# A change to a kernel

A Trainium2 kernel in raw Bass. Each change is traced through the code before it is run; then its result is given, and at the end why.

## The inputs

From the reference program:

~~~python
kernel_name = 'mk_gnn_resnorm_d2_gnn_r32_673f43'
_drawn_inputs = setup_inputs
def setup_inputs(seed: int=0):
    np.random.seed(seed)
    _w = jnp.asarray
    def _rec_inputs():
        import jax
        import jax.numpy as jnp
        _gk = jax.random.key(seed)
        x = 0.5001 + 0.2887 * jax.random.normal(jax.random.fold_in(_gk, 1), (3125, 128), jnp.float32)
        _s = jax.random.randint(jax.random.fold_in(_gk, 2), (50000,), 0, 3125, jnp.int32)
        _d = jax.random.randint(jax.random.fold_in(_gk, 3), (50000,), 0, 3125, jnp.int32)
        _loop = jnp.arange(3125, dtype=jnp.int32)
        src = jnp.concatenate([_s, _d, _loop])
        dst = jnp.concatenate([_d, _s, _loop])
        _o = jnp.argsort(dst, stable=True)
        src = src[_o]
        dst = dst[_o]
        edge_type_9 = jax.random.randint(jax.random.fold_in(_gk, 12), (103125,), 0, 9, jnp.int32)
        return (x, src, dst, edge_type_9)
    x, src, dst, edge_type_9 = _rec_inputs()
    def _L0_gnn_setup():
        import jax, jax.numpy as jnp
        import numpy as np
        N_NODES = 50000
        HIDDEN = 128
        N_REL = 9
        N_LAYERS = 3
        N_EDGES = 18750
        key = jax.random.key(seed)
        k1, k2, k3, k4, k5 = jax.random.split(key, 5)
        edge_index = jax.random.randint(k1, (2, N_EDGES), 0, N_NODES, dtype=jnp.int64 if jax.config.jax_enable_x64 else jnp.int32)
        edge_type = jax.random.randint(k2, (N_EDGES,), 0, N_REL, dtype=edge_index.dtype)
        embeddings = jax.random.uniform(k3, (N_NODES, HIDDEN), dtype=jnp.float32)
        weights = jax.random.uniform(k4, (N_LAYERS, N_REL, HIDDEN, HIDDEN), dtype=jnp.float32)
        biases = jax.random.uniform(k5, (N_LAYERS, N_REL, HIDDEN), dtype=jnp.float32)
        return {'edge_index': edge_index, 'edge_type': edge_type, 'embeddings': embeddings, 'weights': weights, 'biases': biases}
    _L0_gnn_all = _L0_gnn_setup()
    _L0_gnn_in = {k: v for k, v in _L0_gnn_all.items() if k in ('weights', 'biases')}
    del _L0_gnn_all
    def _L1_gnn_setup():
        import jax, jax.numpy as jnp
        import numpy as np
        N_NODES = 1250
        N_EDGES = 20000
        D_FEAT = 128
        key = jax.random.key(seed)
        k1, k2, k3, k4 = jax.random.split(key, 4)
        x = jax.random.normal(k1, (N_NODES, D_FEAT), dtype=jnp.float32)
        beta = jax.random.uniform(k2, (1,), dtype=jnp.float32)
        row = jax.random.randint(k3, (N_EDGES,), 0, N_NODES)
        col = (row + 1 + jax.random.randint(k4, (N_EDGES,), 0, N_NODES - 1)) % N_NODES
        edge_index = jnp.stack([row, col]).astype(jnp.int64)
        return {'x': x, 'beta': beta, 'edge_index': edge_index}
    _L1_gnn_all = _L1_gnn_setup()
    _L1_gnn_in = {k: v for k, v in _L1_gnn_all.items() if k in ('beta',)}
    del _L1_gnn_all
    return {'x': x, 'src': src, 'dst': dst, 'edge_type_9': edge_type_9, 'L0_gnn_weights': _L0_gnn_in['weights'], 'L0_gnn_biases': _L0_gnn_in['biases'], 'L1_gnn_beta': _L1_gnn_in['beta']}
def setup_inputs(seed=0):
    import zlib
    import numpy as np
    out = dict(_drawn_inputs(seed))
    spreads = {}
    factors = {}
    for name, (base, spread) in spreads.items():
        noise = np.random.default_rng([zlib.crc32(name.encode()), seed]).standard_normal(out[name].shape)
        drawn = base * np.exp(spread * noise) if base else spread * noise
        out[name] = jnp.asarray(drawn.astype(out[name].dtype))
    for name, factor in factors.items():
        out[name] = (out[name] * factor).astype(out[name].dtype)
    return out
~~~

## The kernel

This version passes the check below. Parts that the changes do not touch are left out, as marked.

~~~python
from contextlib import ExitStack
import concourse.bass as bass
from concourse import mybir
F32 = mybir.dt.float32
BF16 = mybir.dt.bfloat16
I32 = mybir.dt.int32
I16 = mybir.dt.int16
ALU = mybir.AluOpType
ACT = mybir.ActivationFunctionType
AX = mybir.AxisListType
P = 128
U = 8
HALF = 4
G = 2
RING = 24
BIG = 1.0e30
EPS = 1e-05
NO_ROW = 999
def gnn_program(nc, x, src, dst, edge_type, weights, biases, beta, out):
    N, D = x.shape
    E = src.shape[0]
    L, R = weights.shape[0], weights.shape[1]
    NB = -(-N // P)
    NP = NB * P
    LAST = N - (NB - 1) * P
    RF = R * D
    ET = -(-E // (P * U)) * U
    FULL = E // ET
    REST = E - FULL * ET
    assert D == P and FULL == P - 1 and G == 2
    NK = NB + 1
    PAD_ROW = NB * P
    GP = G * P
    NT = -(-(E + NB * (GP - 1)) // GP * G // U) * U
    NG = NT // G
    TW = NT + RING
    SLACK = P * ET - E
    assert (E + NB * (GP - 1)) // GP * G <= NT and NT + G * -(-SLACK // GP) <= TW
    SG = RING // G
    LEAD = NG % SG
    assert LEAD > 5 and RING % HALF == 0 and LEAD * G % HALF == 0
    PAYS = 4
    HL = 2 * D + 4
    G3 = 3 * D
    XC = RF // G3
    XB = 5
    XU = 5
    assert NB % XU == 0 and RF % G3 == 0
    table = nc.dram_tensor("sorted_edges", (P * TW, PAYS), I32, kind="Internal").ap()
    xt = nc.dram_tensor("x_of_type", (R * NP, D), F32, kind="Internal").ap()
    yt = nc.dram_tensor("attended_rows", (NP, HL), F32, kind="Internal").ap()
    with ExitStack() as ctx:
        def sb(name, shape, dt=F32):
            return ctx.enter_context(nc.sbuf_tensor(name, shape, dt))
        def sem(name):
            return ctx.enter_context(nc.semaphore(name))
        nodes = sb("nodes", [P, NB, D])
        wsb = sb("wsb", [P, L * R, D])
        bias = sb("bias", [P, L * RF])
        hT = sb("hT", [P, NP])
        ident = sb("ident", [P, P])
        identb = sb("identb", [P, P], BF16)
        zerob = sb("zerob", [P, 512], BF16)
        iota_r = sb("iota_r", [P, P])
        srt = sb("srt", [P, TW, PAYS], I32)
        rowf = sb("rowf", [P, TW])
        blk = sb("blk", [P, TW])
        blki = sb("blki", [P, TW], I32)
        betab = sb("betab", [P, 1])
        idx = sb("idx", [P, RING], I32)
        oh = sb("oh", [P, U, P])
        sm = sb("sm", [P, 12, NK])
        smi = sb("smi", [P, 2, NK], I32)
        REGION = 27 * 1024
        region = sb("region", [P, REGION])
        used = [0]
        def part(words, dt=F32):
            a = region[:, used[0]:used[0] + words]
            used[0] += words
            assert used[0] <= REGION, used[0]
            return a if dt == F32 else a.bitcast(dt)
# ... lines 82 to 88 left out
        tmp, tmpi = blk[:, 0:ET], blki[:, 0:ET]
        srci, dsti, typei = (hT[:, n * ET:(n + 1) * ET].bitcast(I32) for n in range(3))
        used[0] = 0
        grow = part(U * D).rearrange("p (u d) -> p u d", u=U)
# ... lines 93 to 95 left out
        gat = part(RING * HL).rearrange("p (u w) -> p u w", u=RING)
        rows = part(NB * HL).rearrange("p (b w) -> p b w", b=NB)
        acc = part(NB * (D + 1)).rearrange("p (b w) -> p b w", b=NB)
        gt = part(2 * GP).rearrange("p (s w) -> p s w", s=2)
        yb = part(2 * P).rearrange("p (s w) -> p s w", s=2)
        neg = part(GP, BF16).rearrange("p (s w) -> p s w", s=2)
        pr = part(2 * GP).rearrange("p (s w) -> p s w", s=2)
        pt = part(2 * GP).rearrange("p (s w) -> p s w", s=2)
        nmn = part(4)
        nold = part(4)
        scl = part(4)
        tmx = part(4)
        fin = part(NB * D).rearrange("p (b w) -> p b w", b=NB)
# ... lines 109 to 112 left out
        nm = sb("nm", [P, NB])
        ps = ctx.enter_context(nc.psum_tensor("ps", [P, 8, 512], F32))
        agg = ps[:, 0:7, :].rearrange("p k n -> p (k n)")
        s_edges = sem("s_edges")
        s_const = sem("s_const")
        s_pool = sem("s_pool")
        s_d = sem("s_d")
        s_a = sem("s_a")
# ... lines 121 to 129 left out
        s_idx = sem("s_idx")
        s_g = [sem(f"s_g{u}") for u in range(RING)]
# ... lines 132 to 134 left out
        s_tr = sem("s_tr")
        s_gt = sem("s_gt")
        s_ny = sem("s_ny")
        s_sc = sem("s_sc")
        s_mx = sem("s_mx")
        s_nm = sem("s_nm")
        s_no = sem("s_no")
        s_up = sem("s_up")
        s_ex = sem("s_ex")
        s_pt = sem("s_pt")
        s_pc = sem("s_pc")
        s_pv = sem("s_pv")
        s_ac = sem("s_ac")
        s_out = sem("s_out")
        marks = {}
        block = ctx.enter_context(nc.Block())
        def reg_wait(eng, s, value):
            eng.wait_ge(s, value)
            eng.nop(nofuse=True)
        @block.vector
        def _(dve):
            steps = [0]
            def step(ins, mark=None):
                steps[0] += 1
                ins.then_inc(s_d, 1)
                dve.wait_ge(s_d, steps[0])
                if mark:
                    marks[mark] = steps[0]
            dve.sem_inc(s_used, U)
            dve.sem_inc(s_pv, SG)
# ... lines 165 to 219 left out
            with dve.Fori(0, ET // U - 1) as i:
                for h in range(2):
# ... lines 222 to 224 left out
                    nc_.tensor_copy(sring[:, h * HALF:(h + 1) * HALF, :],
                                    pay[:, bass.ds(i * U + (U + h * HALF), HALF), :]).then_inc(s_sidx, 1)
            dve.wait_ge(s_pool, 8)
            step(nc_.memset(blk[:, :], 0.0))
            for b in range(NB - 1):
                step(nc_.scalar_tensor_tensor(out=blk[:, :], in0=rowf[:, :], scalar=te[:, b:b + 1],
                                              in1=blk[:, :], op0=ALU.is_ge, op1=ALU.add))
            step(nc_.tensor_copy(blki[:, :], blk[:, :]), "blocks")
            dve.wait_ge(s_srt, 16)
            step(nc_.tensor_copy(rowf[:, :], srt[:, :, 2]))
            def put_idx(word, lo, h):
                nc_.tensor_copy(idx[:, h * HALF:(h + 1) * HALF],
                                srt[:, bass.ds(lo, HALF), word]).then_inc(s_idx, 1)
# ... lines 238 to 281 left out
            def layer_norm(z, y):
                for b in range(NB):
                    ins = nc_.bn_stats(stats[:, b, :], z[:, b, :])
                step(ins)
                for b in range(NB):
                    ins = nc_.bn_aggr(mv[:, b, :], stats[:, b, :])
                step(ins)
                step(nc_.tensor_scalar(mv[:, :, 1], mv[:, :, 1], EPS, None, ALU.add), f"var{len(roots)}")
                roots.append(0)
                dve.wait_ge(s_a, len(roots))
                step(nc_.reciprocal(mv[:, :, 1], mv[:, :, 1]))
                for b in range(NB):
                    ins = nc_.tensor_scalar(y(b), z[:, b, :], mv[:, b, 0:1], mv[:, b, 1:2],
                                            ALU.subtract, ALU.mult)
                step(ins)
# ... lines 297 to 318 left out
            step(nc_.tensor_tensor(nm[:, :], ss, rt, ALU.mult))
            step(nc_.tensor_tensor(nm[:, :], nm[:, :], rt, ALU.mult))
            step(nc_.tensor_scalar(nm[:, :], nm[:, :], betab[:, 0:1], -1.0, ALU.mult, ALU.mult))
            step(nc_.tensor_copy(acc, rows[:, :, D:2 * D + 1]))
# ... lines 323 to 330 left out
            def attend_step(k, j, on):
                later = k is not j
                if 0 in on:
                    s = j % 2
                    b = dve.value_load(blki[0:1, bass.ds(k * G, 1)], min_val=0, max_val=NB - 1)
                    if later or j >= 2:
                        reg_wait(dve, s_sc, k - 1)
                    for t in range(G):
                        nc_.tensor_scalar(neg[:, s, t * P:(t + 1) * P], iota_r[:, :],
                                          rowf[:, bass.ds(k * G + t, 1)], -BIG,
                                          ALU.not_equal, ALU.mult).then_inc(s_ny, 1)
                    nc_.tensor_copy(yb[:, s, :], hT[:, bass.ds(b * P, P)]).then_inc(s_ny, 1)
                if 1 in on:
                    s = (j - 1) % 2
                    v = k - 1
                    b = dve.value_load(blki[0:1, bass.ds(v * G, 1)], min_val=0, max_val=NB - 1)
                    if later or j >= 3:
                        dve.wait_ge(s_ex, v * 2 - 2)
                    if later or j >= 2:
                        reg_wait(dve, s_up, v)
                    nc_.tensor_copy(nold[:, s:s + 1], nm[:, bass.ds(b, 1)]).then_inc(s_no, 1)
                    dve.wait_ge(s_sc, v + 1)
                    nc_.tensor_reduce(tmx[:, s:s + 1], ps[:, 2 + s, 0:GP], AX.X, ALU.max).then_inc(s_mx, 1)
                    dve.wait_ge(s_no, v + 1)
                    dve.wait_ge(s_mx, v + 1)
                    nc_.scalar_tensor_tensor(out=nmn[:, s:s + 1], in0=tmx[:, s:s + 1], scalar=-1.0,
                                             in1=nold[:, s:s + 1], op0=ALU.mult,
                                             op1=ALU.min).then_inc(s_nm, 1)
                    reg_wait(dve, s_nm, v + 1)
                    nc_.tensor_copy(nm[:, bass.ds(b, 1)], nmn[:, s:s + 1]).then_inc(s_up, 1)
                if 5 in on:
                    v = k - 5
                    b = dve.value_load(blki[0:1, bass.ds(v * G, 1)], min_val=0, max_val=NB - 1)
                    dve.wait_ge(s_pv, v + (SG + 1))
                    if later or j >= 6:
                        reg_wait(dve, s_ac, v)
                    a = acc.rearrange("p b w -> p (b w)")[:, bass.ds(b * (D + 1), D + 1)]
                    nc_.scalar_tensor_tensor(out=a, in0=a, scalar=scl[:, (j - 5) % 4:(j - 5) % 4 + 1],
                                             in1=ps[:, 6 + (j - 5) % 2, 0:D + 1],
                                             op0=ALU.mult, op1=ALU.add).then_inc(s_ac, 1)
                if 0 in on and j % 2 == 1:
                    q = j // 2 + 4
                    if later or q * HALF >= RING:
                        reg_wait(dve, s_tr, k + (2 * (4 - RING // HALF) + 1))
                    put_idx(1, k * G + (4 * HALF - G), q % (RING // HALF))
            for k in range(LEAD):
                attend_step(k, k, [t for t in (0, 1, 5) if k >= t])
            with dve.Fori(0, NG // SG) as i:
                for j in range(LEAD, LEAD + SG):
                    attend_step(i * SG + j, j, [0, 1, 5])
            for k in range(NG, NG + 5):
                attend_step(k, k - NG + LEAD + 2 * SG, [t for t in (1, 5) if k - t < NG])
            dve.wait_ge(s_ac, NG)
            den = sm[:, 11, 0:NB]
            step(nc_.reciprocal(den, acc[:, :, D]))
            for b in range(NB):
                ins = nc_.scalar_tensor_tensor(out=fin[:, b, :], in0=acc[:, b, 0:D], scalar=den[:, b:b + 1],
                                               in1=rows[:, b, D:2 * D], op0=ALU.mult, op1=ALU.add)
# ... lines 389 to 427 left out
        def _(pool):
# ... lines 429 to 432 left out
            nc_.iota(iota_r[:, :], pattern=[[1, P]], base=0, channel_multiplier=0,
                     allow_small_or_imprecise_dtypes=True).then_inc(s_pool, 1)
            nc_.iota(rowf[:, :], pattern=[[1, TW]], base=0, channel_multiplier=0,
                     allow_small_or_imprecise_dtypes=True).then_inc(s_pool, 1)
            pool.wait_ge(s_pool, 5)
            nc_.affine_select(out=ident[:, :], in_=ident[:, :], compare_op=ALU.not_equal, fill=1.0, base=0,
# ... lines 439 to 441 left out
            pool.wait_ge(s_pool, 7)
            nc_.tensor_copy(identb[:, :], ident[:, :]).then_inc(s_pool, 1)
            pool.wait_ge(s_fill, 16)
            with pool.Fori(0, ET // U) as i:
# ... lines 446 to 451 left out
            def gather(source, to, slot):
                pool.indirect_dma_start(
                    out=to[:, slot, :], out_offset=None, in_=source,
                    in_offset=bass.IndirectOffsetOnAxis(ap=idx[:, slot:slot + 1], axis=0),
                ).then_inc(s_g[slot], 16)
            for l in range(L):
                for u in range(XU):
                    pool.wait_ge(s_xd[u], 16 * (NB // XU) * (l + 1))
                with pool.Fori(0, NT // U) as i:
                    for u in range(U):
# ... lines 462 to 464 left out
                        gather(xt, grow, u)
            pool.wait_ge(s_yt, 16)
            Q0 = LEAD * G // HALF
            for q in range(Q0):
                pool.wait_ge(s_idx, L * (NT // HALF + 2) + q + 1)
                pool.wait_ge(s_pv, 2 * q + 2)
                for u in range(HALF):
                    gather(yt, gat, (q * HALF + u) % RING)
            with pool.Fori(0, NG // SG) as i:
                for q in range(Q0, Q0 + RING // HALF):
                    pool.wait_ge(s_idx, i * (RING // HALF) + (L * (NT // HALF + 2) + q + 1))
                    reg_wait(pool, s_pv, i * SG + (2 * q + 2))
# ... lines 477 to 479 left out
        def _(pe):
# ... lines 481 to 484 left out
            def turn(source):
                for b in range(NB):
                    mm = pe.transpose(ps[:, b // 4, (b % 4) * P:(b % 4 + 1) * P], source(b), ident[:, :])
                    if b % 4 == 3 or b == NB - 1:
                        mm.then_inc(s_t, 1)
# ... lines 490 to 492 left out
            for l in range(L):
# ... lines 494 to 507 left out
                with pe.Fori(0, NT // U) as i:
                    for u in range(U):
                        if u % G == 0:
                            b = pe.value_load(blki[0:1, bass.ds(i * U + u, 1)], min_val=0, max_val=NB - 1)
                        pe.wait_ge(s_g[u], i * 16 + 16 * (NT // U * l + 1))
                        pe.wait_ge(s_oh, i * U + (NT * l + u + 1))
                        pe.matmul(agg[:, bass.ds(b * P, P)], grow[:, u, :], oh[:, u, :], start=False,
                                  stop=False, skip_group_check=True).then_inc(s_used, 1)
            pe.wait_ge(s_d, marks["sums"])
            turn(lambda b: hT[:, b * P:(b + 1) * P])
# ... lines 518 to 520 left out
            def attend_step(k, j, on):
                later = k is not j
                if 0 in on:
                    for t in range(G):
                        slot, turns = (j * G + t) % RING, j * G // RING
                        base = 16 * (NT // U * L) if slot < U else 0
                        if later:
                            pe.wait_ge(s_g[slot], loop * 16 + (base + 16 * turns + 16))
                        else:
                            pe.wait_ge(s_g[slot], base + 16 * turns + 16)
                    if later or j >= 2:
                        pe.wait_ge(s_gt, k - 1)
                    for t in range(G):
                        mm = pe.transpose(ps[:, j % 2, t * P:(t + 1) * P], gat[:, (j * G + t) % RING, 0:D],
                                          ident[:, :])
                    mm.then_inc(s_tr, 1)
                if 1 in on:
                    v, s = k - 1, (j - 1) % 2
                    pe.wait_ge(s_gt, v + 1)
                    pe.wait_ge(s_ny, v * (G + 1) + (G + 1))
                    if later or j >= 3:
                        pe.wait_ge(s_ex, v * 2 - 2)
                    pe.matmul(ps[:, 2 + s, 0:GP], yb[:, s, :], gt[:, s, :], start=True, stop=False)
                    for t in range(G):
                        mm = pe.matmul(ps[:, 2 + s, t * P:(t + 1) * P], neg[:, s, t * P:(t + 1) * P],
                                       identb[:, :], start=False, stop=(t == G - 1))
                    mm.then_inc(s_sc, 1)
                if 3 in on:
                    v, s = k - 3, (j - 3) % 2
                    pe.wait_ge(s_ex, v * 2 + 1)
                    if later or j >= 5:
                        pe.wait_ge(s_pc, v - 1)
                    for t in range(G):
                        mm = pe.transpose(ps[:, 4 + s, t * P:(t + 1) * P], pr[:, s, t * P:(t + 1) * P],
                                          ident[:, :])
                    mm.then_inc(s_pt, 1)
                if 4 in on:
                    v, s = k - 4, (j - 4) % 2
                    pe.wait_ge(s_pc, v + 1)
                    if later or j >= 6:
                        pe.wait_ge(s_ac, v - 1)
                    for t in range(G):
                        mm = pe.matmul(ps[:, 6 + s, 0:D + 1], pt[:, s, t * P:(t + 1) * P],
                                       gat[:, ((j - 4) * G + t) % RING, D:2 * D + 1],
                                       start=(t == 0), stop=(t == G - 1))
                    mm.then_inc(s_pv, 1)
            for k in range(LEAD):
                attend_step(k, k, [t for t in (0, 1, 3, 4) if k >= t])
            with pe.Fori(0, NG // SG) as loop:
                for j in range(LEAD, LEAD + SG):
                    attend_step(loop * SG + j, j, [0, 1, 3, 4])
            for k in range(NG, NG + 4):
                attend_step(k, k - NG + LEAD + 2 * SG, [t for t in (1, 3, 4) if k - t < NG])
        @block.scalar
        def _(act):
# ... lines 576 to 586 left out
            def attend_step(k, j, on):
                later = k is not j
                if 0 in on:
                    s = j % 2
                    act.wait_ge(s_tr, k + 1)
                    if later or j >= 2:
                        act.wait_ge(s_sc, k - 1)
                    act.activation(gt[:, s, :], ps[:, s, 0:GP], ACT.Copy).then_inc(s_gt, 1)
                if 2 in on:
                    v, s = k - 2, (j - 2) % 2
                    act.wait_ge(s_nm, v + 1)
                    if later or j >= 4:
                        act.wait_ge(s_pt, v - 1)
                    act.activation(pr[:, s, :], ps[:, 2 + s, 0:GP], ACT.Exp,
                                   bias=nmn[:, s:s + 1]).then_inc(s_ex, 1)
                    if later or j >= 6:
                        act.wait_ge(s_ac, v - 3)
                    act.activation(scl[:, (j - 2) % 4:(j - 2) % 4 + 1], nold[:, s:s + 1], ACT.Exp,
                                   bias=nmn[:, s:s + 1], scale=-1.0).then_inc(s_ex, 1)
                if 3 in on:
                    v, s = k - 3, (j - 3) % 2
                    act.wait_ge(s_pt, v + 1)
                    if later or j >= 5:
                        act.wait_ge(s_pv, v + (SG - 1))
                    act.activation(pt[:, s, :], ps[:, 4 + s, 0:GP], ACT.Copy).then_inc(s_pc, 1)
            for k in range(LEAD):
                attend_step(k, k, [t for t in (0, 2, 3) if k >= t])
            with act.Fori(0, NG // SG) as i:
                for j in range(LEAD, LEAD + SG):
                    attend_step(i * SG + j, j, [0, 2, 3])
            for k in range(NG, NG + 3):
                attend_step(k, k - NG + LEAD + 2 * SG, [t for t in (2, 3) if k - t < NG])
            act.wait_ge(s_d, marks["var2"])
            act.activation(mv[:, :, 1], mv[:, :, 1], ACT.Sqrt).then_inc(s_a, 1)
_INS = ['x', 'src', 'dst', 'edge_type_9', 'L0_gnn_weights', 'L0_gnn_biases', 'L1_gnn_beta']
def kernel(**inputs):
# ... lines 623 to 628 left out
    for name in _INS:
        a = _np.ascontiguousarray(inputs[name])
        arrays[f"in_{name}_dram"] = a
        args.append(nc.dram_tensor(f"in_{name}_dram", a.shape, _mybir.dt.from_np(a.dtype), kind="ExternalInput").ap())
    n, d = inputs['x'].shape
    args.append(nc.dram_tensor("out_0_dram", (n, d), _mybir.dt.float32, kind="ExternalOutput").ap())
# ... lines 635 to 638 left out
~~~

## The check

Each version is built for the chip and then run in the instruction-level simulator with its race detector on. The run must end, and the outputs must be finite and agree with the reference within bounds. A version can fail by a data race, a semaphore race, a deadlock, NaN or inf, wrong values, a read of memory that it has not written, or a refusal by the build. The simulator fills memory that was never written with NaN and refuses most reads of bytes that still belong to an earlier tile.

## Change 1, to the kernel above

~~~diff
--- before.py
+++ after.py
@@ -36,9 +36,12 @@
     TW = NT + RING
     SLACK = P * ET - E
     assert (E + NB * (GP - 1)) // GP * G <= NT and NT + G * -(-SLACK // GP) <= TW
-    SG = RING // G
-    LEAD = NG % SG
-    assert LEAD > 5 and RING % HALF == 0 and LEAD * G % HALF == 0
+    SG = HALF // G
+    SR = RING // HALF
+    NS = NT // HALF
+    LEAD = NS % SR + SR
+    GP2 = SG * GP
+    assert SG == 2 and RING % HALF == 0 and NT % HALF == 0 and SR % 2 == 0 and LEAD % 2 == 0
     PAYS = 4
     HL = 2 * D + 4
     G3 = 3 * D
@@ -60,17 +63,24 @@
         hT = sb("hT", [P, NP])
         ident = sb("ident", [P, P])
         identb = sb("identb", [P, P], BF16)
+        maskb = sb("maskb", [P, P], BF16)
         zerob = sb("zerob", [P, 512], BF16)
         iota_r = sb("iota_r", [P, P])
         srt = sb("srt", [P, TW, PAYS], I32)
         rowf = sb("rowf", [P, TW])
         blk = sb("blk", [P, TW])
-        blki = sb("blki", [P, TW], I32)
+        iota_g = sb("iota_g", [P, NG])
+        fresh = sb("fresh", [P, NG])
+        hist = sb("hist", [P, NG + 1])
+        blkc = sb("blkc", [P, NG], I32)
+        blka = sb("blka", [P, NG], I32)
         betab = sb("betab", [P, 1])
         idx = sb("idx", [P, RING], I32)
         oh = sb("oh", [P, U, P])
         sm = sb("sm", [P, 12, NK])
         smi = sb("smi", [P, 2, NK], I32)
+        wide = sb("wide", [P, TW], I32)
+        nodes_i = wide[:, :]
         REGION = 27 * 1024
         region = sb("region", [P, REGION])
         used = [0]
@@ -86,7 +96,7 @@
         keyb = part(ET // 2, BF16)
         pos = part(ET)
         posi = part(ET, I32)
-        tmp, tmpi = blk[:, 0:ET], blki[:, 0:ET]
+        tmp, tmpi = blk[:, 0:ET], nodes_i[:, 0:ET]
         srci, dsti, typei = (hT[:, n * ET:(n + 1) * ET].bitcast(I32) for n in range(3))
         used[0] = 0
         grow = part(U * D).rearrange("p (u d) -> p u d", u=U)
@@ -96,21 +106,23 @@
         gat = part(RING * HL).rearrange("p (u w) -> p u w", u=RING)
         rows = part(NB * HL).rearrange("p (b w) -> p b w", b=NB)
         acc = part(NB * (D + 1)).rearrange("p (b w) -> p b w", b=NB)
-        gt = part(2 * GP).rearrange("p (s w) -> p s w", s=2)
-        yb = part(2 * P).rearrange("p (s w) -> p s w", s=2)
-        neg = part(GP, BF16).rearrange("p (s w) -> p s w", s=2)
-        pr = part(2 * GP).rearrange("p (s w) -> p s w", s=2)
-        pt = part(2 * GP).rearrange("p (s w) -> p s w", s=2)
-        nmn = part(4)
-        nold = part(4)
-        scl = part(4)
-        tmx = part(4)
+        gt = part(2 * GP2).rearrange("p (s w) -> p s w", s=2)
+        yb = part(2 * SG * P).rearrange("p (s w) -> p s w", s=2)
+        neg = part(GP2, BF16).rearrange("p (s w) -> p s w", s=2)
+        pr = part(2 * GP2).rearrange("p (s w) -> p s w", s=2)
+        pt = part(2 * GP2).rearrange("p (s w) -> p s w", s=2)
+        ntm = part(2 * SG).rearrange("p (s w) -> p s w", s=2)
+        old = part(2 * SG).rearrange("p (s w) -> p s w", s=2)
+        dif = part(2 * SG).rearrange("p (s w) -> p s w", s=2)
+        scl = part(SR * SG).rearrange("p (s w) -> p s w", s=SR)
         fin = part(NB * D).rearrange("p (b w) -> p b w", b=NB)
         sq = part(D)
         ltri, ones = oh[:, 0, :], oh[:, 1, :]
         stats = sb("stats", [P, NB, 6])
         mv = sb("mv", [P, NB, 2])
-        nm = sb("nm", [P, NB])
+        selfm = sb("selfm", [P, NB])
+        lastm = sb("lastm", [P, NB])
+        fold = sb("fold", [P, 4, NB])
         ps = ctx.enter_context(nc.psum_tensor("ps", [P, 8, 512], F32))
         agg = ps[:, 0:7, :].rearrange("p k n -> p (k n)")
         s_edges = sem("s_edges")
@@ -136,11 +148,13 @@
         s_gt = sem("s_gt")
         s_ny = sem("s_ny")
         s_sc = sem("s_sc")
+        s_yb = sem("s_yb")
         s_mx = sem("s_mx")
         s_nm = sem("s_nm")
-        s_no = sem("s_no")
-        s_up = sem("s_up")
+        s_od = sem("s_od")
+        s_df = sem("s_df")
         s_ex = sem("s_ex")
+        s_sl = sem("s_sl")
         s_pt = sem("s_pt")
         s_pc = sem("s_pc")
         s_pv = sem("s_pv")
@@ -148,6 +162,9 @@
         s_out = sem("s_out")
         marks = {}
         block = ctx.enter_context(nc.Block())
+        def block_of(eng, offsets, k, most):
+            return nc.values_load_multi_w_load_instructions(
+                offsets[0:1, bass.ds(k * SG, SG)], engines=[eng.engine], min_val=0, max_val=most)[1]
         def reg_wait(eng, s, value):
             eng.wait_ge(s, value)
             eng.nop(nofuse=True)
@@ -161,7 +178,7 @@
                 if mark:
                     marks[mark] = steps[0]
             dve.sem_inc(s_used, U)
-            dve.sem_inc(s_pv, SG)
+            dve.sem_inc(s_pv, SR)
             dve.sem_inc(s_xe, XB)
             dve.sem_inc(s_xm, XU * XC)
             nc_ = dve
@@ -224,12 +241,19 @@
                     dve.nop(nofuse=True)
                     nc_.tensor_copy(sring[:, h * HALF:(h + 1) * HALF, :],
                                     pay[:, bass.ds(i * U + (U + h * HALF), HALF), :]).then_inc(s_sidx, 1)
-            dve.wait_ge(s_pool, 8)
-            step(nc_.memset(blk[:, :], 0.0))
+            dve.wait_ge(s_pool, 9)
+            bg = blk[:, 0:NG]
+            step(nc_.memset(bg, 0.0))
+            step(nc_.tensor_scalar(te, te, 1.0 / G, None, ALU.mult))
             for b in range(NB - 1):
-                step(nc_.scalar_tensor_tensor(out=blk[:, :], in0=rowf[:, :], scalar=te[:, b:b + 1],
-                                              in1=blk[:, :], op0=ALU.is_ge, op1=ALU.add))
-            step(nc_.tensor_copy(blki[:, :], blk[:, :]), "blocks")
+                step(nc_.scalar_tensor_tensor(out=bg, in0=iota_g[:, :], scalar=te[:, b:b + 1],
+                                              in1=bg, op0=ALU.is_ge, op1=ALU.add))
+            nc_.tensor_scalar(blkc[:, :], bg, float(P), None, ALU.mult)
+            nc_.tensor_scalar(blka[:, :], bg, float(D + 1), None, ALU.mult)
+            nc_.memset(hist[:, 0:1], BIG)
+            step(nc_.tensor_tensor(fresh[:, 1:NG], bg[:, 1:NG], bg[:, 0:NG - 1], ALU.not_equal))
+            nc_.memset(fresh[:, 0:1], BIG)
+            step(nc_.tensor_scalar(fresh[:, 1:NG], fresh[:, 1:NG], 2 * BIG, -BIG, ALU.mult, ALU.add))
             dve.wait_ge(s_srt, 16)
             step(nc_.tensor_copy(rowf[:, :], srt[:, :, 2]))
             def put_idx(word, lo, h):
@@ -288,7 +312,7 @@
                 step(ins)
                 step(nc_.tensor_scalar(mv[:, :, 1], mv[:, :, 1], EPS, None, ALU.add), f"var{len(roots)}")
                 roots.append(0)
-                dve.wait_ge(s_a, len(roots))
+                dve.wait_ge(s_a, 1 if len(roots) == 1 else 4)
                 step(nc_.reciprocal(mv[:, :, 1], mv[:, :, 1]))
                 for b in range(NB):
                     ins = nc_.tensor_scalar(y(b), z[:, b, :], mv[:, b, 0:1], mv[:, b, 1:2],
@@ -316,10 +340,10 @@
             for b in range(NB):
                 ins = nc_.tensor_scalar(rows[:, b, 0:D], rows[:, b, D:2 * D], rt[:, b:b + 1], None, ALU.mult)
             step(ins, "rows")
-            step(nc_.tensor_tensor(nm[:, :], ss, rt, ALU.mult))
-            step(nc_.tensor_tensor(nm[:, :], nm[:, :], rt, ALU.mult))
-            step(nc_.tensor_scalar(nm[:, :], nm[:, :], betab[:, 0:1], -1.0, ALU.mult, ALU.mult))
-            step(nc_.tensor_copy(acc, rows[:, :, D:2 * D + 1]))
+            step(nc_.tensor_tensor(selfm[:, :], ss, rt, ALU.mult))
+            step(nc_.tensor_tensor(selfm[:, :], selfm[:, :], rt, ALU.mult))
+            step(nc_.tensor_scalar(selfm[:, :], selfm[:, :], betab[:, 0:1], -1.0, ALU.mult, ALU.mult))
+            step(nc_.memset(acc, 0.0))
             for b in range(0, NB, 4):
                 n = min(4, NB - b)
                 dve.wait_ge(s_t, T0 + 7 + b // 4 + 1)
@@ -329,63 +353,84 @@
             for q in range(4):
                 put_idx(1, q * HALF, q)
             def attend_step(k, j, on):
+                s = j % 2
                 later = k is not j
                 if 0 in on:
-                    s = j % 2
-                    b = dve.value_load(blki[0:1, bass.ds(k * G, 1)], min_val=0, max_val=NB - 1)
                     if later or j >= 2:
-                        reg_wait(dve, s_sc, k - 1)
-                    for t in range(G):
-                        nc_.tensor_scalar(neg[:, s, t * P:(t + 1) * P], iota_r[:, :],
-                                          rowf[:, bass.ds(k * G + t, 1)], -BIG,
-                                          ALU.not_equal, ALU.mult).then_inc(s_ny, 1)
-                    nc_.tensor_copy(yb[:, s, :], hT[:, bass.ds(b * P, P)]).then_inc(s_ny, 1)
-                if 1 in on:
-                    s = (j - 1) % 2
-                    v = k - 1
-                    b = dve.value_load(blki[0:1, bass.ds(v * G, 1)], min_val=0, max_val=NB - 1)
-                    if later or j >= 3:
-                        dve.wait_ge(s_ex, v * 2 - 2)
+                        dve.wait_ge(s_sc, k - 1)
+                    nc_.tensor_tensor(
+                        neg[:, s, :].rearrange("p (t r) -> p t r", t=HALF),
+                        iota_r[:, :].unsqueeze(1).to_broadcast([P, HALF, P]),
+                        rowf[:, bass.ds(k * HALF, HALF)].unsqueeze(2).to_broadcast([P, HALF, P]),
+                        ALU.not_equal).then_inc(s_ny, 1)
+                if 4 in on:
+                    v = k - 4
+                    dve.wait_ge(s_sl, v + 1)
+                    dve.wait_ge(s_pv, v + (SR + 1))
+                    bs = block_of(dve, blka, v, (NB - 1) * (D + 1))
+                    for g in range(SG):
+                        if g or later or j >= 5:
+                            reg_wait(dve, s_ac, v * SG + g)
+                        a = acc.rearrange("p b w -> p (b w)")[:, bass.ds(bs[g], D + 1)]
+                        nc_.scalar_tensor_tensor(out=a, in0=a, scalar=scl[:, (j - 4) % SR, g:g + 1],
+                                                 in1=ps[:, 6 + s, g * GP:g * GP + D + 1],
+                                                 op0=ALU.mult, op1=ALU.add).then_inc(s_ac, 1)
+                if 0 in on:
+                    dve.wait_ge(s_sc, k + 1)
+                    nc_.tensor_reduce(ntm[:, s, :], ps[:, 2 + s, :].rearrange("p (g e) -> p g e", g=SG),
+                                      AX.X, ALU.max, negate=True).then_inc(s_mx, 1)
+                    reg_wait(dve, s_mx, k + 1)
+                    new = hist[:, bass.ds(k * SG + 1, SG)]
+                    was = hist[:, bass.ds(k * SG, 1)]
+                    nc_.tensor_tensor_scan(new, fresh[:, bass.ds(k * SG, SG)], ntm[:, s, :], was,
+                                           ALU.max, ALU.min).then_inc(s_nm, 1)
+                    reg_wait(dve, s_nm, k + 1)
+                    nc_.tensor_tensor(old[:, s, :], hist[:, bass.ds(k * SG, SG)],
+                                      fresh[:, bass.ds(k * SG, SG)], ALU.max).then_inc(s_od, 1)
                     if later or j >= 2:
-                        reg_wait(dve, s_up, v)
-                    nc_.tensor_copy(nold[:, s:s + 1], nm[:, bass.ds(b, 1)]).then_inc(s_no, 1)
-                    dve.wait_ge(s_sc, v + 1)
-                    nc_.tensor_reduce(tmx[:, s:s + 1], ps[:, 2 + s, 0:GP], AX.X, ALU.max).then_inc(s_mx, 1)
-                    dve.wait_ge(s_no, v + 1)
-                    dve.wait_ge(s_mx, v + 1)
-                    nc_.scalar_tensor_tensor(out=nmn[:, s:s + 1], in0=tmx[:, s:s + 1], scalar=-1.0,
-                                             in1=nold[:, s:s + 1], op0=ALU.mult,
-                                             op1=ALU.min).then_inc(s_nm, 1)
-                    reg_wait(dve, s_nm, v + 1)
-                    nc_.tensor_copy(nm[:, bass.ds(b, 1)], nmn[:, s:s + 1]).then_inc(s_up, 1)
-                if 5 in on:
-                    v = k - 5
-                    b = dve.value_load(blki[0:1, bass.ds(v * G, 1)], min_val=0, max_val=NB - 1)
-                    dve.wait_ge(s_pv, v + (SG + 1))
-                    if later or j >= 6:
-                        reg_wait(dve, s_ac, v)
-                    a = acc.rearrange("p b w -> p (b w)")[:, bass.ds(b * (D + 1), D + 1)]
-                    nc_.scalar_tensor_tensor(out=a, in0=a, scalar=scl[:, (j - 5) % 4:(j - 5) % 4 + 1],
-                                             in1=ps[:, 6 + (j - 5) % 2, 0:D + 1],
-                                             op0=ALU.mult, op1=ALU.add).then_inc(s_ac, 1)
-                if 0 in on and j % 2 == 1:
-                    q = j // 2 + 4
-                    if later or q * HALF >= RING:
-                        reg_wait(dve, s_tr, k + (2 * (4 - RING // HALF) + 1))
-                    put_idx(1, k * G + (4 * HALF - G), q % (RING // HALF))
+                        dve.wait_ge(s_sl, k - 1)
+                    reg_wait(dve, s_od, k + 1)
+                    nc_.tensor_tensor(dif[:, s, :], new, old[:, s, :], ALU.subtract).then_inc(s_df, 1)
+                    if later or j >= 2:
+                        reg_wait(dve, s_tr, k - 1)
+                    put_idx(1, k * HALF + 4 * HALF, (j + 4) % SR)
             for k in range(LEAD):
-                attend_step(k, k, [t for t in (0, 1, 5) if k >= t])
-            with dve.Fori(0, NG // SG) as i:
-                for j in range(LEAD, LEAD + SG):
-                    attend_step(i * SG + j, j, [0, 1, 5])
-            for k in range(NG, NG + 5):
-                attend_step(k, k - NG + LEAD + 2 * SG, [t for t in (1, 5) if k - t < NG])
-            dve.wait_ge(s_ac, NG)
-            den = sm[:, 11, 0:NB]
-            step(nc_.reciprocal(den, acc[:, :, D]))
+                attend_step(k, k, [t for t in (0, 4) if k >= t])
+            with dve.Fori(0, (NS - LEAD) // SR) as i:
+                for j in range(LEAD, LEAD + SR):
+                    attend_step(i * SR + j, j, [0, 4])
+            for k in range(NS, NS + 4):
+                attend_step(k, k - NS + LEAD + 2 * SR, [4])
+            te, til = sm[:, 6, 0:NB], sm[:, 5, 0:NB]
+            step(nc_.tensor_scalar(te, te, -1.0, None, ALU.add))
+            step(nc_.memset(te[:, NB - 1:NB], float(NG - 1)))
+            step(nc_.memset(lastm[:, :], 0.0))
             for b in range(NB):
-                ins = nc_.scalar_tensor_tensor(out=fin[:, b, :], in0=acc[:, b, 0:D], scalar=den[:, b:b + 1],
-                                               in1=rows[:, b, D:2 * D], op0=ALU.mult, op1=ALU.add)
+                step(nc_.scalar_tensor_tensor(out=fin[:, 0:4, :].rearrange("p b w -> p (b w)")[:, 0:NG],
+                                              in0=iota_g[:, :], scalar=te[:, b:b + 1],
+                                              in1=hist[:, 1:NG + 1], op0=ALU.is_equal, op1=ALU.mult,
+                                              accum_out=lastm[:, b:b + 1]))
+            step(nc_.memset(til[:, NB - 1:NB], 1.0))
+            step(nc_.tensor_scalar(til, til, 0.0, None, ALU.is_equal))
+            step(nc_.tensor_scalar(til, til, 2 * BIG, -BIG, ALU.mult, ALU.add))
+            step(nc_.tensor_tensor(lastm[:, :], lastm[:, :], til, ALU.max))
+            both, w_acc, w_self, den = (fold[:, n, :] for n in range(4))
+            step(nc_.tensor_tensor(both, lastm[:, :], selfm[:, :], ALU.min))
+            step(nc_.tensor_tensor(w_acc, both, lastm[:, :], ALU.subtract))
+            step(nc_.tensor_tensor(w_self, both, selfm[:, :], ALU.subtract), "weights")
+            dve.wait_ge(s_a, 3)
+            step(nc_.tensor_tensor(den, acc[:, :, D], w_acc, ALU.mult))
+            step(nc_.tensor_tensor(den, den, w_self, ALU.add))
+            step(nc_.reciprocal(den, den))
+            step(nc_.tensor_tensor(w_acc, w_acc, den, ALU.mult))
+            step(nc_.tensor_tensor(w_self, w_self, den, ALU.mult))
+            step(nc_.tensor_scalar(w_self, w_self, 1.0, None, ALU.add))
+            for b in range(NB):
+                ins = nc_.tensor_scalar(fin[:, b, :], rows[:, b, D:2 * D], w_self[:, b:b + 1], None, ALU.mult)
+            step(ins)
+            for b in range(NB):
+                ins = nc_.scalar_tensor_tensor(out=fin[:, b, :], in0=acc[:, b, 0:D], scalar=w_acc[:, b:b + 1],
+                                               in1=fin[:, b, :], op0=ALU.mult, op1=ALU.add)
             step(ins)
             roots.append(0)
             layer_norm(fin, lambda b: fin[:, b, :])
@@ -432,7 +477,7 @@
             nc_.memset(ones, 1.0).then_inc(s_pool, 1)
             nc_.iota(iota_r[:, :], pattern=[[1, P]], base=0, channel_multiplier=0,
                      allow_small_or_imprecise_dtypes=True).then_inc(s_pool, 1)
-            nc_.iota(rowf[:, :], pattern=[[1, TW]], base=0, channel_multiplier=0,
+            nc_.iota(iota_g[:, :], pattern=[[1, NG]], base=0, channel_multiplier=0,
                      allow_small_or_imprecise_dtypes=True).then_inc(s_pool, 1)
             pool.wait_ge(s_pool, 5)
             nc_.affine_select(out=ident[:, :], in_=ident[:, :], compare_op=ALU.not_equal, fill=1.0, base=0,
@@ -441,6 +486,7 @@
                               pattern=[[1, P]], channel_multiplier=-1).then_inc(s_pool, 1)
             pool.wait_ge(s_pool, 7)
             nc_.tensor_copy(identb[:, :], ident[:, :]).then_inc(s_pool, 1)
+            nc_.tensor_scalar(maskb[:, :], ident[:, :], -BIG, None, ALU.mult).then_inc(s_pool, 1)
             pool.wait_ge(s_fill, 16)
             with pool.Fori(0, ET // U) as i:
                 for u in range(U):
@@ -464,16 +510,15 @@
                             reg_wait(pool, s_used, i * U + (NT * l + u + HALF))
                         gather(xt, grow, u)
             pool.wait_ge(s_yt, 16)
-            Q0 = LEAD * G // HALF
-            for q in range(Q0):
+            for q in range(LEAD):
                 pool.wait_ge(s_idx, L * (NT // HALF + 2) + q + 1)
-                pool.wait_ge(s_pv, 2 * q + 2)
+                pool.wait_ge(s_pv, q + 1)
                 for u in range(HALF):
                     gather(yt, gat, (q * HALF + u) % RING)
-            with pool.Fori(0, NG // SG) as i:
-                for q in range(Q0, Q0 + RING // HALF):
-                    pool.wait_ge(s_idx, i * (RING // HALF) + (L * (NT // HALF + 2) + q + 1))
-                    reg_wait(pool, s_pv, i * SG + (2 * q + 2))
+            with pool.Fori(0, (NS - LEAD) // SR) as i:
+                for q in range(LEAD, LEAD + SR):
+                    pool.wait_ge(s_idx, i * SR + (L * (NT // HALF + 2) + q + 1))
+                    reg_wait(pool, s_pv, i * SR + (q + 1))
                     for u in range(HALF):
                         gather(yt, gat, (q * HALF + u) % RING)
         @block.tensor
@@ -507,11 +552,11 @@
                               skip_group_check=True)
                 with pe.Fori(0, NT // U) as i:
                     for u in range(U):
-                        if u % G == 0:
-                            b = pe.value_load(blki[0:1, bass.ds(i * U + u, 1)], min_val=0, max_val=NB - 1)
+                        if u % HALF == 0:
+                            bs = block_of(pe, blkc, i * (U // HALF) + u // HALF, (NB - 1) * P)
                         pe.wait_ge(s_g[u], i * 16 + 16 * (NT // U * l + 1))
                         pe.wait_ge(s_oh, i * U + (NT * l + u + 1))
-                        pe.matmul(agg[:, bass.ds(b * P, P)], grow[:, u, :], oh[:, u, :], start=False,
+                        pe.matmul(agg[:, bass.ds(bs[u % HALF // G], P)], grow[:, u, :], oh[:, u, :], start=False,
                                   stop=False, skip_group_check=True).then_inc(s_used, 1)
             pe.wait_ge(s_d, marks["sums"])
             turn(lambda b: hT[:, b * P:(b + 1) * P])
@@ -519,58 +564,60 @@
             turn(lambda b: rows[:, b, 0:D])
             pe.wait_ge(s_d, marks["turned"])
             def attend_step(k, j, on):
+                s = j % 2
                 later = k is not j
                 if 0 in on:
-                    for t in range(G):
-                        slot, turns = (j * G + t) % RING, j * G // RING
-                        base = 16 * (NT // U * L) if slot < U else 0
-                        if later:
-                            pe.wait_ge(s_g[slot], loop * 16 + (base + 16 * turns + 16))
-                        else:
-                            pe.wait_ge(s_g[slot], base + 16 * turns + 16)
+                    for t in range(HALF):
+                        slot, turns = (j * HALF + t) % RING, j // SR
+                        landed = 16 * (NT // U * L if slot < U else 0) + 16 * turns + 16
+                        pe.wait_ge(s_g[slot], loop * 16 + landed if later else landed)
                     if later or j >= 2:
                         pe.wait_ge(s_gt, k - 1)
-                    for t in range(G):
-                        mm = pe.transpose(ps[:, j % 2, t * P:(t + 1) * P], gat[:, (j * G + t) % RING, 0:D],
+                    for t in range(HALF):
+                        mm = pe.transpose(ps[:, s, t * P:(t + 1) * P], gat[:, (j * HALF + t) % RING, 0:D],
                                           ident[:, :])
                     mm.then_inc(s_tr, 1)
-                if 1 in on:
-                    v, s = k - 1, (j - 1) % 2
-                    pe.wait_ge(s_gt, v + 1)
-                    pe.wait_ge(s_ny, v * (G + 1) + (G + 1))
-                    if later or j >= 3:
-                        pe.wait_ge(s_ex, v * 2 - 2)
-                    pe.matmul(ps[:, 2 + s, 0:GP], yb[:, s, :], gt[:, s, :], start=True, stop=False)
-                    for t in range(G):
-                        mm = pe.matmul(ps[:, 2 + s, t * P:(t + 1) * P], neg[:, s, t * P:(t + 1) * P],
-                                       identb[:, :], start=False, stop=(t == G - 1))
-                    mm.then_inc(s_sc, 1)
-                if 3 in on:
-                    v, s = k - 3, (j - 3) % 2
-                    pe.wait_ge(s_ex, v * 2 + 1)
-                    if later or j >= 5:
+                if 2 in on:
+                    v = k - 2
+                    pe.wait_ge(s_ex, v + 1)
+                    if later or j >= 4:
                         pe.wait_ge(s_pc, v - 1)
-                    for t in range(G):
+                    for t in range(HALF):
                         mm = pe.transpose(ps[:, 4 + s, t * P:(t + 1) * P], pr[:, s, t * P:(t + 1) * P],
                                           ident[:, :])
                     mm.then_inc(s_pt, 1)
-                if 4 in on:
-                    v, s = k - 4, (j - 4) % 2
+                if 3 in on:
+                    v = k - 3
                     pe.wait_ge(s_pc, v + 1)
-                    if later or j >= 6:
-                        pe.wait_ge(s_ac, v - 1)
-                    for t in range(G):
-                        mm = pe.matmul(ps[:, 6 + s, 0:D + 1], pt[:, s, t * P:(t + 1) * P],
-                                       gat[:, ((j - 4) * G + t) % RING, D:2 * D + 1],
-                                       start=(t == 0), stop=(t == G - 1))
+                    if later or j >= 5:
+                        pe.wait_ge(s_ac, v * SG - SG)
+                    for t in range(HALF):
+                        g = t // G
+                        mm = pe.matmul(ps[:, 7 - s, g * GP:g * GP + D + 1],
+                                       pt[:, 1 - s, t * P:(t + 1) * P],
+                                       gat[:, ((j - 3) * HALF + t) % RING, D:2 * D + 1],
+                                       start=(t % G == 0), stop=(t % G == G - 1))
                     mm.then_inc(s_pv, 1)
+                if 0 in on:
+                    pe.wait_ge(s_gt, k + 1)
+                    pe.wait_ge(s_yb, k + 1)
+                    pe.wait_ge(s_ny, k + 1)
+                    if later or j >= 2:
+                        pe.wait_ge(s_ex, k - 1)
+                    for g in range(SG):
+                        pe.matmul(ps[:, 2 + s, g * GP:(g + 1) * GP], yb[:, s, g * P:(g + 1) * P],
+                                  gt[:, s, g * GP:(g + 1) * GP], start=True, stop=False)
+                        for t in range(g * G, (g + 1) * G):
+                            mm = pe.matmul(ps[:, 2 + s, t * P:(t + 1) * P], neg[:, s, t * P:(t + 1) * P],
+                                           maskb[:, :], start=False, stop=(t % G == G - 1))
+                    mm.then_inc(s_sc, 1)
             for k in range(LEAD):
-                attend_step(k, k, [t for t in (0, 1, 3, 4) if k >= t])
-            with pe.Fori(0, NG // SG) as loop:
-                for j in range(LEAD, LEAD + SG):
-                    attend_step(loop * SG + j, j, [0, 1, 3, 4])
-            for k in range(NG, NG + 4):
-                attend_step(k, k - NG + LEAD + 2 * SG, [t for t in (1, 3, 4) if k - t < NG])
+                attend_step(k, k, [t for t in (0, 2, 3) if k >= t])
+            with pe.Fori(0, (NS - LEAD) // SR) as loop:
+                for j in range(LEAD, LEAD + SR):
+                    attend_step(loop * SR + j, j, [0, 2, 3])
+            for k in range(NS, NS + 3):
+                attend_step(k, k - NS + LEAD + 2 * SR, [t for t in (2, 3) if k - t < NS])
         @block.scalar
         def _(act):
             for l in range(L):
@@ -585,37 +632,46 @@
             act.activation(sm[:, 10, 0:NB], sm[:, 9, 0:NB], ACT.Sqrt).then_inc(s_a, 1)
             act.wait_ge(s_d, marks["turned"])
             def attend_step(k, j, on):
+                s = j % 2
                 later = k is not j
                 if 0 in on:
-                    s = j % 2
+                    bs = block_of(act, blkc, k, (NB - 1) * P)
+                    if later or j >= 2:
+                        reg_wait(act, s_sc, k - 1)
+                    for g in range(SG):
+                        ins = act.copy(yb[:, s, g * P:(g + 1) * P], hT[:, bass.ds(bs[g], P)])
+                    ins.then_inc(s_yb, 1)
                     act.wait_ge(s_tr, k + 1)
-                    if later or j >= 2:
-                        act.wait_ge(s_sc, k - 1)
-                    act.activation(gt[:, s, :], ps[:, s, 0:GP], ACT.Copy).then_inc(s_gt, 1)
+                    act.activation(gt[:, s, :], ps[:, s, :], ACT.Copy).then_inc(s_gt, 1)
                 if 2 in on:
-                    v, s = k - 2, (j - 2) % 2
-                    act.wait_ge(s_nm, v + 1)
+                    v = k - 2
+                    act.wait_ge(s_pt, v + 1)
                     if later or j >= 4:
+                        act.wait_ge(s_pv, v + (SR - 1))
+                    act.activation(pt[:, s, :], ps[:, 4 + s, :], ACT.Copy).then_inc(s_pc, 1)
+                if 1 in on:
+                    v = k - 1
+                    if later or j >= 3:
                         act.wait_ge(s_pt, v - 1)
-                    act.activation(pr[:, s, :], ps[:, 2 + s, 0:GP], ACT.Exp,
-                                   bias=nmn[:, s:s + 1]).then_inc(s_ex, 1)
-                    if later or j >= 6:
-                        act.wait_ge(s_ac, v - 3)
-                    act.activation(scl[:, (j - 2) % 4:(j - 2) % 4 + 1], nold[:, s:s + 1], ACT.Exp,
-                                   bias=nmn[:, s:s + 1], scale=-1.0).then_inc(s_ex, 1)
-                if 3 in on:
-                    v, s = k - 3, (j - 3) % 2
-                    act.wait_ge(s_pt, v + 1)
-                    if later or j >= 5:
-                        act.wait_ge(s_pv, v + (SG - 1))
-                    act.activation(pt[:, s, :], ps[:, 4 + s, 0:GP], ACT.Copy).then_inc(s_pc, 1)
+                    reg_wait(act, s_nm, v + 1)
+                    for g in range(SG):
+                        ins = act.activation(pr[:, 1 - s, g * GP:(g + 1) * GP],
+                                             ps[:, 3 - s, g * GP:(g + 1) * GP], ACT.Exp,
+                                             bias=hist[:, bass.ds(v * SG + (g + 1), 1)])
+                    ins.then_inc(s_ex, 1)
+                    if later or j >= SR + 1:
+                        act.wait_ge(s_ac, v * SG - (SR - 1) * SG)
+                    act.wait_ge(s_df, v + 1)
+                    act.activation(scl[:, (j - 1) % SR, :], dif[:, 1 - s, :], ACT.Exp).then_inc(s_sl, 1)
             for k in range(LEAD):
-                attend_step(k, k, [t for t in (0, 2, 3) if k >= t])
-            with act.Fori(0, NG // SG) as i:
-                for j in range(LEAD, LEAD + SG):
-                    attend_step(i * SG + j, j, [0, 2, 3])
-            for k in range(NG, NG + 3):
-                attend_step(k, k - NG + LEAD + 2 * SG, [t for t in (2, 3) if k - t < NG])
+                attend_step(k, k, [t for t in (0, 1, 2) if k >= t])
+            with act.Fori(0, (NS - LEAD) // SR) as i:
+                for j in range(LEAD, LEAD + SR):
+                    attend_step(i * SR + j, j, [0, 1, 2])
+            for k in range(NS, NS + 2):
+                attend_step(k, k - NS + LEAD + 2 * SR, [t for t in (1, 2) if k - t < NS])
+            act.wait_ge(s_d, marks["weights"])
+            act.activation(fold[:, 1:3, :], fold[:, 1:3, :], ACT.Exp).then_inc(s_a, 1)
             act.wait_ge(s_d, marks["var2"])
             act.activation(mv[:, :, 1], mv[:, :, 1], ACT.Sqrt).then_inc(s_a, 1)
 _INS = ['x', 'src', 'dst', 'edge_type_9', 'L0_gnn_weights', 'L0_gnn_biases', 'L1_gnn_beta']
~~~

### Trace

1. The hunks in diff order.
 - Constants: `SG` = 2 groups per step, `SR`, `NS`, a new `LEAD`, `GP2`.
 - Buffers: `maskb`, `iota_g`, `fresh`, `hist`, `blkc`, `blka`, `wide`; `blki` goes and `tmpi` moves to `wide`.
 - Region parts for `gt`, `yb`, `neg`, `pr`, `pt` double; `ntm`, `old`, `dif`, a six-deep `scl`, `selfm`, `lastm`, `fold` arrive.
 - Semaphores `s_yb`, `s_od`, `s_df`, `s_sl` replace `s_no`, `s_up`; `s_pv` is preloaded with `SR`.
 - DVE: block numbers per group, the `fresh` flags, the s_a wait, `selfm`, zeroed `acc`, a new `attend_step`, a new fold.
 - Pool: `iota_g` replaces the `rowf` iota, `maskb`, gather waits.
 - PE and ACT: new `attend_step`; `blkc` offsets; a fold Exp on ACT.

2. Constants. E = 103125, NB = 25, ET = 808, NT = 856, NG = 428, TW = 880. Then SR = 6, NS = 214, LEAD = 214 % 6 + 6 = 10. All asserted parities hold. The loop has (214-10)/6 = 34 trips, j = 10..15; the last k is 33*6+15 = 213. Tail j = k - 214 + 22 = k - 192, and 192 is a multiple of 6, so slots and parity agree.

3. Space. The printed tensors: `nodes`, `wsb`, `bias`, `hT` 53248 bytes; the small constants through `iota_r` 2560; `srt` 14080; `rowf` and `blk` 7040; the five NG-sized ones 8564; `betab`, `idx`, `oh`, `sm`, `smi` 5652; `wide` 3520; region 110592; the rest 1400. That is 206656 against about 212,800 usable, so about 6,100 remain. Within the region, visible parts are 24437 of 27648 words; lines 93 to 95 are left out, so this sum cannot be completed.

4. Block offsets. `te` counts tiles; groups hold two tiles, so `te` times 1/G is exact when ends are even, as the old load at `u % G == 0` needed. `blkc` reaches 24*128 = 3072, and 3072+128 = 3200 fits `hT`. `blka` reaches 24*129 = 3096, and +129 = 3225 is the size of `acc`. PE's layer loop loads groups 4i..4i+1, then 4i+2..4i+3, and `bs[u % HALF // G]` picks the right one. PE's load precedes its `s_oh` wait, as the old one did, so its order rests on left-out lines 494 to 507. The mark "blocks" is dropped too; no printed line reads it, and left-out ones cannot be judged.

5. First writes. `hist[:, 0:1]` gets BIG; `fresh[:, 0:1]` BIG; the remaining `fresh` becomes +BIG or -BIG. `maskb` is the ninth `s_pool` increment, after the wait for 7, and DVE waits for 9. PE reads `maskb` only after "turned", a later DVE step. `iota_g` is covered by the same wait.

6. Is the masking unchanged? `neg` now holds 0 or 1 and the moving operand is `ident` times -BIG. Output [r, e] = neg[e, r] * -BIG, as before. BIG in bf16 rounds up to about 1.0004e30. For a fresh, fully masked row the scan gives min(BIG, 1.0004e30) = BIG; Exp of -1.0004e30 + 1e30 is 0. Nothing infinite arises.

7. The scan: state = min(max(fresh, state), ntm). A fresh group drops the old state, otherwise the running minimum continues. `old` = max(hist, fresh) is BIG for a fresh group, so `dif` is about -1e30 and `scl` = 0: `acc`, zeroed at start, restarts. Each scan reads `was` written by the prior one, and `reg_wait(dve, s_nm, k + 1)` in the prior step closes that.

8. DVE at k = 0: `neg`, reduce after s_sc 1, scan, old, dif, put_idx q = 4. At k = 2: s_sc >= 1 frees neg[0]; s_sl >= 1 frees dif[0]; s_tr >= 1 frees idx slot 0. At k = 213, `srt` columns 868..871 lie under 880. Phase 4 takes v = k-4: s_pv >= v+7 is the preload of 6 plus pv 0..v; bank 6+s has the parity of v.

9. Could the loop's `dve.wait_ge(s_sc, k - 1)` before a register-addressed `rowf` read matter, where the old code used `reg_wait`? The awaited data concerns the static `neg[:, s, :]`, and `rowf` is not written in this phase. PE's passing lines put a register-valued `s_oh` wait right before a register-addressed matmul, so the pairing itself builds there; for DVE the printed lines do not settle it.

10. PE. Scores at k use bank 2+s and wait s_ex >= k-1, so exp k-2 is done, and that exp followed the DVE reduce through s_nm. Phase 3 writes bank 7-s for v = k-3 and waits s_ac >= 2(v-1), which is both folds of v-2. Does the second `start=True` in one bank harm group 0? The Trainium skill, page "PSUM — Partial Sum Buffer", says first_mm clears bits over the bank and not data; group 0's matmuls are all issued earlier and none follows, and matmuls complete in order. Data stays.

11. ACT. `yb[s]` and `gt[s]` are rewritten after s_sc >= k-1. `pt[s]` waits s_pv >= v+5, that is pv through v-2. `pr[1-s]` waits s_pt >= v-1. `scl` slot v % 6 waits s_ac >= 2(v-5), exactly the folds of v-6; the first such wait is j = 7, v = 6, value 2. The bias `hist[v*2+g+1]` follows `reg_wait(act, s_nm, v + 1)`.

12. Gathers. q waits s_pv >= q+1, meaning pv through q-6, which last read those slots. PE's landed count at j = 10 is turn 1, at j = 12 turn 2, plus 16 per trip; slots under 8 add the layer base. All agree.

13. A cycle? PE score k needs ACT step k phase 0 and exp k-2 from ACT step k-1. That exp needs DVE scan k-2, which needs score k-2. PE phase 2 at k needs exp k-2; phase 3 needs pc k-3 from ACT step k-1. DVE phase 4 at k needs pv k-4 from PE step k-1. Gather k needs idx from DVE step k-4 and pv k-6. Every edge points to an earlier point, so no ring forms. Tails: PE 214..216, ACT 214..215, DVE 214..217 cover v up to 213.

14. PSUM sharing. At any moment ACT reads 0/1, 4/5 and the score bank after the DVE reduce; DVE reads 6/7 behind s_pv, PE rewrites behind s_ac. No two engines are unordered on one bank.

15. Fold. `lastm` picks `hist` at te-1, NG-1 for the last block; `both` is the smaller negated maximum; the two Exp weights rescale `acc` and the self term; `w_self` gains 1 for the residual, matching the old `acc` seeded with rows. Pad rows have lastm = BIG, weight 0, self weight 1, so den is not 0. ACT's order is var0, rt, weights, var2, so s_a is 3 then 4, as waited; "var2" keeps its name since the roots list is 2 long. The dropped `s_ac` wait: many DVE steps, each waited, separate the last `acc` write from its read on a strict FIFO queue. That rows 5 and 6 of `sm` still hold tile counts and ends rests on left-out lines.

16. No traced place fails. The riskiest new access is ACT's read of `hist` while DVE extends it, closed by `reg_wait(act, s_nm, v + 1)` and disjoint columns. Residual doubt lies in unseen lines: the mark "blocks", the region sum, the `sm` rows. The forecast is that the version passes.

Verdict before the run: it passes the check (chance of passing: 76 in 100).

### Result

The version passed the check.

## Why change 1 passed

A near version failed with a data race:

~~~text
RaceCondition: Single-core race (core 0)
READ(region) without proper synchronization with prior op WRITE(region) which is Activation instruction #184, but this READ is only synchronized with Activation instructions through #180.
Prior Instruction I-5656 : ACT Activation wait:S[s_df]>=R[Activation_tmp_5433] out=[dt.float32@region_set+20077:[[27648, 128], [1, 2]]] in=[dt.float32@region_set+20069:[[27648, 128], [1, 2]], 0, 1, 0] func=ActivationFunctionType.Exp  update:S[s_sl]++1
[cut]
~~~

From that version to this one:

~~~diff
--- before.py
+++ after.py
@@ -42,5 +42,5 @@
     LEAD = NS % SR + SR
     GP2 = SG * GP
-    assert SG == 2 and RING % HALF == 0 and NT % HALF == 0 and SR % 4 == 2 and LEAD % 2 == 0
+    assert SG == 2 and RING % HALF == 0 and NT % HALF == 0 and SR % 2 == 0 and LEAD % 2 == 0
     PAYS = 4
     HL = 2 * D + 4
@@ -115,5 +115,5 @@
         old = part(2 * SG).rearrange("p (s w) -> p s w", s=2)
         dif = part(2 * SG).rearrange("p (s w) -> p s w", s=2)
-        scl = part(4 * SG).rearrange("p (s w) -> p s w", s=4)
+        scl = part(SR * SG).rearrange("p (s w) -> p s w", s=SR)
         fin = part(NB * D).rearrange("p (b w) -> p b w", b=NB)
         sq = part(D)
@@ -373,5 +373,5 @@
                             reg_wait(dve, s_ac, v * SG + g)
                         a = acc.rearrange("p b w -> p (b w)")[:, bass.ds(bs[g], D + 1)]
-                        nc_.scalar_tensor_tensor(out=a, in0=a, scalar=scl[:, j % 4, g:g + 1],
+                        nc_.scalar_tensor_tensor(out=a, in0=a, scalar=scl[:, (j - 4) % SR, g:g + 1],
                                                  in1=ps[:, 6 + s, g * GP:g * GP + D + 1],
                                                  op0=ALU.mult, op1=ALU.add).then_inc(s_ac, 1)
@@ -660,8 +660,8 @@
                                              bias=hist[:, bass.ds(v * SG + (g + 1), 1)])
                     ins.then_inc(s_ex, 1)
-                    if later or j >= 5:
-                        act.wait_ge(s_ac, v * SG - 3 * SG)
+                    if later or j >= SR + 1:
+                        act.wait_ge(s_ac, v * SG - (SR - 1) * SG)
                     act.wait_ge(s_df, v + 1)
-                    act.activation(scl[:, (j - 1) % 4, :], dif[:, 1 - s, :], ACT.Exp).then_inc(s_sl, 1)
+                    act.activation(scl[:, (j - 1) % SR, :], dif[:, 1 - s, :], ACT.Exp).then_inc(s_sl, 1)
             for k in range(LEAD):
                 attend_step(k, k, [t for t in (0, 1, 2) if k >= t])
~~~

The easiest place to break is the `scl` ring between ACT's write and DVE's fold, because slots follow the unrolled `j` and the loop repeats every `SR` = 6 steps. `scl[:, (j - 1) % SR, :]` writes v = k-1 and `scl[:, (j - 4) % SR, g:g + 1]` reads v = k-4. Period 6 divides the trip, so slot v % 6 holds across it. `dve.wait_ge(s_sl, v + 1)` orders the read; `act.wait_ge(s_ac, v * SG - (SR - 1) * SG)` holds each overwrite until v-6 is folded.

The near version used period 4, which does not divide 6. At the second trip's first step (k = 16, j = 10) DVE wants v = 12, written at j = 13 into slot 0, but reads `j % 4` = slot 2, written for v = 14 at j = 15. Its wait covers v = 12 only. In the message, summing the parts from `gat` on puts `dif` at word 20069, so output 20077 is `scl` slot 2. After waiting for score 15, DVE is ordered behind ACT's `gt` copy (likely #180); pt, two pr and the `scl` Exp follow, giving #184. The rule comes from code and message: where a ring's slot is computed from the unrolled index of a hardware loop and its entries are still to be read after the back edge, the ring depth must divide the unroll.

The trace in hindsight. The forecast was right. Step 11 decided it for writes, with step 2's multiples of 6. The read slot `(j - 4) % SR` and its `s_sl` wait were never worked through.
Step 6, "rounds up to about 1.0004e30": the bf16 value is 1.578125 × 2^99, about 1.0003e30; the Exp is still 0.
Step 7, "`dif` is about -1e30 and `scl` = 0": a fully masked row in a fresh group gives BIG - BIG = 0 and `scl` = 1; harmless, as `acc` is zero there.
Step 15, "`w_self` gains 1 for the residual, matching the old `acc` seeded with rows": the old seed of `acc` was the self term; the old residual was `in1=rows[:, b, D:2 * D]` in `fin`, and the added 1 stands for that. The sum is the same.
Steps 3, 4, 9 and 15 leaned on unseen lines or builder behaviour. The pass settles the space, the unread "blocks" mark, the `sm` rows and the `rowf` wait for build and simulator. The message's `dif` offset implies `gat` likely starts at word 0, sharing `grow`'s words.

To carry over. When a ring's slot is computed from the unrolled index of a hardware loop, check that the ring depth divides the unroll, and compare write slot, read slot and both waits on the first step after the back edge.
